# A change to a kernel

A Trainium2 kernel in raw Bass. Each change is traced through the code before it is run; then its result is given, and at the end why.

## The inputs

The reference program's inputs, by name, type and shape:

~~~text
x: float32 [16, 128, 160, 160]
L0_conv_proj_w: float32 [64, 128]
L0_conv_dw1_w3: float32 [64, 1, 3, 3]
L0_conv_dw1_b3: float32 [64]
L0_conv_dw1_w5: float32 [64, 1, 5, 5]
L0_conv_dw1_b5: float32 [64]
L0_conv_dw2_w7: float32 [64, 1, 7, 7]
L0_conv_dw2_b7: float32 [64]
L0_conv_dw2_w9: float32 [64, 1, 9, 9]
L0_conv_dw2_b9: float32 [64]
L0_conv_dw2_w11: float32 [64, 1, 11, 11]
L0_conv_dw2_b11: float32 [64]
L0_conv_att1_w: float32 [2, 64]
L0_conv_att1_b: float32 [2]
L0_conv_att2_w: float32 [3, 64]
L0_conv_att2_b: float32 [3]
L0_conv_sp_w: float32 [2, 2, 7, 7]
L0_conv_sp_b: float32 [2]
~~~

## The kernel

This version passes the check below. Parts that the changes do not touch are left out, as marked.

~~~python
from contextlib import ExitStack
import concourse.bass as bass
from concourse import mybir
ALU = mybir.AluOpType
ACT = mybir.ActivationFunctionType
AX = mybir.AxisListType
F32 = mybir.dt.float32
BF16 = mybir.dt.bfloat16
I32 = mybir.dt.int32
H = W = 160
PIX = H * W
C, C2 = 128, 64
K1 = (3, 5)
K2 = (7, 9, 11)
DIL = 3
Q1 = 4
RIN1, ROUT1 = 32, 28
NB1 = 6
T1 = W // Q1
TO1 = T1 + 1
N1 = NB1 * TO1
J1 = 11
WB1 = 8 * RIN1
NPH = DIL
RPH = 54
PO2 = 82
N2 = NPH * PO2
PADL = 3
PW = W + 2 * PADL
J2 = 13
WB2 = J2 * 64
SHIFTS2 = (0, -1, -2, -3, 1, 2)
RANGE2 = {0: (0, 82), -1: (2, 82), -2: (5, 82), -3: (8, 82), 1: (0, 77), 2: (0, 74)}
G = 4
NG = C2 // G
HROWS = NB1 * ROUT1
CHS = HROWS * W
CHUNK = 800
SUB = CHUNK // 2
FILLS = [(0, 7), (7, 14), (14, 20), (20, 27), (27, 34), (34, 40)]
NF = len(FILLS)
MAP_STEPS = 2 + 2 * C2
MEAN_STEPS, ROUTE_STEPS = 17, 30
NEG = -3.4028235e38
SPB = 40
def conv_block(nc, x, proj_w, w1, b1, w2, b2, att1_w, att1_b, att2_w, att2_b, sp_w, sp_b, out):
    B = x.shape[0]
    ctx = ExitStack()
    with ctx:
        def sb(name, shape, dt=F32):
            return ctx.enter_context(nc.sbuf_tensor(name, shape, dt))
        def sem(name):
            return ctx.enter_context(nc.semaphore(name))
        def dram(name, shape, dt=F32):
            return nc.dram_tensor(name, shape, dt).ap()
        pad1_d = dram("pad1_d", (2 * C2 * J1, 64))
        pad2_d = dram("pad2_d", (3 * C2 * J2, 128))
        padsp_d = dram("padsp_d", (28, 128))
        band1_d = dram("band1_d", (RIN1, 2, C2, J1 * 32))
        band2_d = dram("band2_d", (64, 3, C2, J2 * 64))
        bandsp_d = dram("bandsp_d", (48, 28, 64))
        bias_d = dram("bias_d", (5, C2))
        att_d = dram("att_d", (B, C, CHS))
        map_d = dram("map_d", (B, 4, 168, W))
        gate_d = dram("gate_d", (B, 3, PIX), BF16)
        xs = sb("xs", [128, 2, RIN1, W])
        xr = sb("xr", [128, W, RIN1])
        xp = sb("xp", [128, C2, NB1, T1])
        w1t = sb("w1t", [128, 2, G, WB1])
        w2t = sb("w2t", [128, G, WB2])
        st1 = sb("st1", [128, 2, NB1 * W])
        st2 = sb("st2", [128, 2, 2, NPH * W])
        ph = sb("ph", [128, 2, G, NPH, PW])
        dx = sb("dx", [128, 2, CHUNK])
        da = sb("da", [128, 2, CHUNK])
        gmix = sb("gmix", [128, 1920], BF16)
        gt = gmix[0:3, 0:2 * CHUNK].rearrange("p (a n) -> p a n", a=2)
        gparts = gmix[64:64 + SPB, :].rearrange("p (a n) -> p a n", a=3)
        ones3 = sb("ones3", [3, 128], BF16)
        wsp = sb("wsp", [128, 7, 128])
        acc1 = sb("acc1", [128, 2, N1])
        acc2 = sb("acc2", [128, 2, N2])
# ... lines 83 to 90 left out
        projt = sb("projt", [C, C2])
# ... lines 92 to 98 left out
        part = sb("part", [128, NB1, 6])
        stats = sb("stats", [128, 5, 5])
# ... lines 101 to 107 left out
        psP = [ctx.enter_context(nc.psum_tensor(f"psP{i}", [128, 512], F32)) for i in range(2)]
        ps1 = [ctx.enter_context(nc.psum_tensor(f"psConv1_{i}", [128, 512], F32)) for i in range(2)]
        ps2 = [ctx.enter_context(nc.psum_tensor(f"psConv2_{i}", [128, 512], F32)) for i in range(2)]
        psG = [ctx.enter_context(nc.psum_tensor(f"psGate{i}", [128, 512], F32)) for i in range(2)]
# ... lines 112 to 114 left out
        pad2 = xpf[0:C2, o2:o2 + 3 * J2 * 128].rearrange("p (v j z) -> p v j z", v=3, j=J2)
        o3 = o2 + 3 * J2 * 128
        padsp = xpf[0:1, o3:o3 + 28 * 128].rearrange("p (r z) -> p r z", z=128)
        oS = o3 + 28 * 128
        waits_met = sem("waits_met")
        s_wnat = sem("s_wnat")
        s_padzero = sem("s_padzero")
        s_pad = sem("s_pad")
        s_pad_d = sem("s_pad_d")
        s_band = sem("s_band")
        s_init = sem("s_init")
        s_wsp = sem("s_wsp")
        s_mapzero = sem("s_mapzero")
        x_loaded = [sem(f"x_loaded{i}") for i in range(2)]
        x_zeroed = sem("x_zeroed")
        xr_ready = sem("xr_ready")
        proj_mm = sem("proj_mm")
        proj_evac = sem("proj_evac")
        stats_ready = sem("stats_ready")
        stats_mm = sem("stats_mm")
        route_steps = sem("route_steps")
        pool_ready = sem("pool_ready")
        logits_mm = sem("logits_mm")
        idx_ready = sem("idx_ready")
        bias_loaded = sem("bias_loaded")
        w1_loaded = [sem(f"w1_loaded{i}") for i in range(2)]
        w2_loaded = [sem(f"w2_loaded{i}") for i in range(G)]
        w2_copied = sem("w2_copied")
        ph_loaded = [sem(f"ph_loaded{i}") for i in range(2)]
        ph_copied = sem("ph_copied")
        conv1_mm = sem("conv1_mm")
        conv1_evac = sem("conv1_evac")
        acc1_steps = sem("acc1_steps")
# ... lines 148 to 164 left out
        out_stored = [sem(f"out_stored{i}") for i in range(2)]
        def wait(eng, s, value):
            if isinstance(value, int) and value <= 0:
                return
            eng.wait_ge(s, value)
        def wait_alone(eng, s, value):
            if isinstance(value, int) and value <= 0:
                return
            eng.wait_ge(s, value)
            eng.sem_inc(waits_met)
        def repeat(eng, lo, hi, body, written=0):
            for i in range(lo, min(lo + written, hi)):
                body(i)
            if lo + written < hi:
                with eng.Fori(lo + written, hi) as i:
                    body(i)
        def samples(eng, body):
            body(0, True, False)
            body(1, False, False)
            with eng.Fori(2, B - 1) as s:
                body(s, False, False)
            body(B - 1, False, True)
        def peel(s):
            return 1 if isinstance(s, int) and s < 2 else 0
        def neg_step(ap, count):
            return bass.AP(ap.tensor, ap.offset, [list(ap.ap[0]), [-1, count]])
        def store_maps(eng, s, m):
            wait_alone(eng, nat_ready, s + 1)
            v = nat1[32 * m:32 * m + 28, :].rearrange("p (b w) -> p b w", w=W)
            d = map_d[s, m, 3:3 + 140, :].rearrange("(b i) w -> i b w", i=ROUT1)
            eng.dma_start(d, v[:, 0:5, :]).then_inc(maps_stored[m], 16)
            eng.dma_start(map_d[s, m, 143:163, :], v[0:20, 5, :]).then_inc(maps_stored[m], 16)
            v = nat2[64 * m:64 * m + RPH, :].rearrange("p (r w) -> p r w", w=W)
            d = map_d[s, 2 + m, 3:3 + 159, :].rearrange("(i r) w -> i r w", r=NPH)
            eng.dma_start(d[0:48, :, :], v[0:48, :, :]).then_inc(maps_stored[m], 16)
            eng.dma_start(d[48:53, :, :], v[48:53, :, :]).then_inc(maps_stored[m], 16)
            eng.dma_start(map_d[s, 2 + m, 162:163, :], v[53:54, 0, :]).then_inc(maps_stored[m], 16)
        block = ctx.enter_context(nc.Block())
        @block.sync
        def _(sp):
            with nc.allow_non_contiguous_dma(reason="small weights, once"):
                o = 0
                for w in (*w1, *w2):
                    n = w.shape[2] * w.shape[3]
                    sp.dma_start(wnat[:, o:o + n], w.rearrange("c a h w -> c (a h w)")).then_inc(s_wnat, 16)
                    o += n
                sp.dma_start(spw[:, :], bass.AP(sp_w.tensor, sp_w.offset, [[196, 1], [1, 196]])).then_inc(s_wnat, 16)
                sp.dma_start(projt[:, :], proj_w.rearrange("o c -> c o")).then_inc(s_wnat, 16)
                sp.dma_start(a1t[:, :], att1_w.rearrange("o c -> c o")).then_inc(s_wnat, 16)
                sp.dma_start(a2t[:, :], att2_w.rearrange("o c -> c o")).then_inc(s_wnat, 16)
                for v in range(2):
                    sp.dma_start(b1n[:, v:v + 1], bass.AP(b1[v].tensor, 0, [[1, C2], [1, 1]])).then_inc(s_wnat, 16)
                sp.dma_start(attb[:, 0:2], bass.AP(att1_b.tensor, 0, [[2, 1], [1, 2]])).then_inc(s_wnat, 16)
                sp.dma_start(attb[:, 2:5], bass.AP(att2_b.tensor, 0, [[3, 1], [1, 3]])).then_inc(s_wnat, 16)
                sp.dma_start(spbt[:, :], bass.AP(sp_b.tensor, 0, [[0, 128], [1, 2]])).then_inc(s_wnat, 16)
                for v, b in enumerate((*b1, *b2)):
                    sp.dma_start(bias_d[v:v + 1, :], bass.AP(b.tensor, 0, [[C2, 1], [1, C2]])).then_inc(s_wnat, 16)
            def load_x(s, b):
                jb = s * NB1 + b
                wait(sp, xr_ready, 2 * (jb - 1))
                lo, hi = max(0, ROUT1 * b - 2), min(H, ROUT1 * b + 30)
                i0 = lo - (ROUT1 * b - 2)
                sp.dma_start(xs[:, b % 2, i0:i0 + hi - lo, :], x[s, :, lo:hi, :]).then_inc(x_loaded[b % 2], 16)
            def load_w1(s, g, v1, q):
                wait(sp, conv1_mm, s * 32 + 2 * g - 2)
                for k in range(Q1):
                    src = band1_d[:, v1, bass.ds(g * G, G), (3 - k) * 32:(3 - k) * 32 + WB1]
                    sp.dma_start(w1t[32 * k:32 * k + 32, q, :, :], src).then_inc(w1_loaded[q], 16)
            def load_w2(s, g, v2, cc):
                wait(sp, conv2_mm, s * C2 + G * g + cc - 3)
                sp.dma_start(w2t[0:64, cc, :], band2_d[:, v2, bass.ds(g * G + cc, 1), :].rearrange("i c z -> i (c z)")
                             ).then_inc(w2_loaded[cc], 16)
            def load_phases(s, g, h, q):
                wait(sp, conv2_mm, s * C2 + G * g - G)
                sp.wait_ge(att1_stored[q], 64 * (s * 8 + h + 1))
                for r in range(NPH):
                    for i0, n in ((0, 48), (48, 6 if r == 0 else 5)):
                        src = bass.AP(att_d.tensor, s * (C * CHS) + g * (G * CHS) + (i0 * NPH + r) * W,
                                      [[NPH * W, n], [CHS, G], [1, W]])
                        sp.dma_start(ph[i0:i0 + n, q, :, r, PADL:PADL + W], src).then_inc(ph_loaded[q], 16)
            def load_chunk(sd, g, cp):
                n = sd * NG + g
                wait_alone(sp, gate_stored, 48 * (sd + 1))
                wait(sp, out_stored[cp], 16 * n)
                px = bass.ds((2 * g + cp) * CHUNK, CHUNK)
                xf = x[sd].rearrange("c h w -> c (h w)")
                sp.dma_start(dx[:, cp, :], xf[:, px]).then_inc(d_loaded[cp], 16)
                sp.dma_start(da[:, cp, :], att_d[sd, :, px]).then_inc(d_loaded[cp], 16)
                sp.dma_start(gt[:, cp, :], gate_d[sd, :, px]).then_inc(d_loaded[cp], 16)
            def exchange_maps(s):
                store_maps(sp, s, 0)
                if isinstance(s, int) and s == 0:
                    sp.wait_ge(s_mapzero, 32)
                for m in range(2):
                    wait_alone(sp, maps_stored[m], 80 * (s + 1))
                wait_alone(sp, sp_mm, 2 * s)
                for m in range(2):
                    for k, t in enumerate((mina[:, :, 3:3 + W], minb)):
                        src = bass.AP(map_d.tensor, s * (4 * 168 * W) + (2 * k + m) * 168 * W,
                                      [[W, 48], [SPB * W, 4], [1, W]])
                        sp.dma_start(t[64 * m:64 * m + 48, :, :], src).then_inc(min_loaded, 16)
            for b in range(2):
                load_x(0, b)
            sp.wait_ge(s_pad_d, 48)
            def expand(band, pad, rows, n, width):
                sp.dma_start(bass.AP(band.tensor, 0, [[width, n], [n * width, rows], [1, width]]),
                             bass.AP(pad.tensor, width - 1, [[2 * width, n], [-1, rows], [1, width]])).then_inc(s_band, 16)
            expand(band1_d, pad1_d, RIN1, 2 * C2 * J1, 32)
            expand(bandsp_d, padsp_d, 48, 28, 64)
# ... lines 274 to 281 left out
            sp.wait_ge(s_band, 48)
            def sample(s, first, last):
                wait_alone(sp, idx_ready, s + 1)
                v1 = sp.value_load(idx[0:1, 0:1], min_val=0, max_val=1)
                v2 = sp.value_load(idx[0:1, 1:2], min_val=0, max_val=2)
                load_w1(s, 0, v1, 0)
                load_w1(s, 1, v1, 1)
                wait_alone(sp, conv1_evac, 32 * s)
                wait_alone(sp, acc1_steps, MAP_STEPS * s)
                wait_alone(sp, conv2_evac, 32 * s)
                wait_alone(sp, acc2_steps, MAP_STEPS * s)
                if first:
                    sp.wait_ge(s_wnat, 16 * 19)
                for t, v in ((bias1, v1 * C2), (bias2, v2 * C2 + 2 * C2)):
                    sp.dma_start(t[:, :], bass.AP(bias_d.tensor, v, [[0, 128], [1, C2]])).then_inc(bias_loaded, 16)
                if not first:
                    exchange_maps(s - 1)
# ... lines 299 to 303 left out
                def conv2_loads(g, h, q, last_group=False):
                    load_w2(s, g, v2, 0)
                    load_w2(s, g, v2, 1)
                    load_w2(s, g, v2, 2)
                    if not first:
                        load_chunk(s - 1, g, 0)
                    if not last_group:
                        load_phases(s, g + 1, h + q, 1 - q)
                    load_w2(s, g, v2, 3)
                    if not first:
                        load_chunk(s - 1, g, 1)
                def groups(h):
                    for q in range(2):
                        load_w1(s, 2 * h + 2 + q, v1, q)
                        conv2_loads(2 * h + q, h, q)
# ... lines 319 to 328 left out
                        load_x(s + 1, b)
                conv2_loads(15, 7, 1, last_group=True)
                if last:
                    exchange_maps(s)
            samples(sp, sample)
            for q in range(2):
                sp.wait_ge(att1_stored[q], 512 * B)
                sp.wait_ge(att2_stored[q], 512 * B)
            def last_chunks(g):
                for cp in range(2):
                    load_chunk(B - 1, g, cp)
            repeat(sp, 0, NG, last_chunks)
        @block.gpsimd
        def _(pool):
            nc.gpsimd.memset(xpf[0:C2, 0:oS], 0.0).then_inc(s_padzero, 1)
            nc.gpsimd.memset(xs[:, 0, 0:2, :], 0.0).then_inc(x_zeroed, 1)
            nc.gpsimd.memset(st1[0:4 * B, 0, :], 0.0)
            nc.gpsimd.memset(wsp[:, :, :], 0.0)
            nc.gpsimd.memset(mina[:, :, :], 0.0)
            nc.gpsimd.memset(ones3[:, :], 1.0)
            nc.gpsimd.memset(ph[:, :, :, :, :], 0.0).then_inc(s_init, 1)
            pool.wait_ge(s_init, 1)
            md = map_d.rearrange("b m h w -> (b m) (h w)")
            pool.dma_start(md[:, 0:3 * W], st1[0:4 * B, 0, 0:3 * W]).then_inc(s_mapzero, 16)
            pool.dma_start(md[:, 163 * W:168 * W], st1[0:4 * B, 0, 0:5 * W]).then_inc(s_mapzero, 16)
            def zero_rows(s, b):
                jb = s * NB1 + b
                wait_alone(pool, xr_ready, 2 * (jb - 1))
                rows = slice(0, 2) if b == 0 else slice(H - (ROUT1 * b - 2), RIN1)
                nc.gpsimd.memset(xs[:, b % 2, rows, :], 0.0).then_inc(x_zeroed, 1)
            zero_rows(0, NB1 - 1)
            def store_chunk(sd, g, cp):
                ci = (sd * NG + g) * 2 + cp
                pool.wait_ge(d_done, 2 * ci + 2)
                of = out[sd].rearrange("c h w -> c (h w)")
                pool.dma_start(of[:, bass.ds((2 * g + cp) * CHUNK, CHUNK)], dx[:, cp, :]).then_inc(out_stored[cp], 16)
            def store_gate(s):
                pool.wait_ge(gate_steps, 6 * (s + 1))
                for k in range(3):
                    d = gate_d[s, k, :].rearrange("(b i w) -> i b w", i=SPB, w=W)
                    pool.dma_start(d, gparts[:, k, :].rearrange("p (b w) -> p b w", w=W)).then_inc(gate_stored, 16)
            def store_att2(s, g, q):
                pool.wait_ge(conv2_evac, s * 32 + 2 * g + 2)
                for ch in range(2):
                    for i0, n in ((0, 48), (48, 6)):
                        d = bass.AP(att_d.tensor, s * (C * CHS) + (g * G + C2 + ch) * CHS + i0 * NPH * W,
                                    [[NPH * W, n], [2 * CHS, 2], [1, NPH * W]])
                        pool.dma_start(d, st2[64 * ch + i0:64 * ch + i0 + n, q, :, :]).then_inc(att2_stored[q], 16)
            def sample(s, first, last):
                def group_stores(g, q):
                    if not first:
                        store_chunk(s - 1, g, 0)
                        store_chunk(s - 1, g, 1)
                    store_att2(s, g, q)
                def groups(h):
                    for q in range(2):
                        group_stores(2 * h + q, q)
# ... lines 386 to 399 left out
            def last_chunks(g):
                for cp in range(2):
                    store_chunk(B - 1, g, cp)
            repeat(pool, 0, NG, last_chunks)
            for cp in range(2):
                pool.wait_ge(out_stored[cp], 16 * NG * B)
            pool.wait_ge(s_band, 48)
            pool.wait_ge(gate_stored, 48 * B)
            for q in range(2):
                pool.wait_ge(att1_stored[q], 512 * B)
                pool.wait_ge(att2_stored[q], 512 * B)
        @block.scalar
        def _(act):
            act.wait_ge(s_pad, 3)
            act.dma_start(pad1_d.rearrange("(v c j) z -> c v (j z)", v=2, c=C2),
                          pad1.rearrange("p v j z -> p v (j z)")).then_inc(s_pad_d, 16)
            act.dma_start(padsp_d.rearrange("(a r) z -> a r z", a=1), padsp).then_inc(s_pad_d, 16)
            act.dma_start(pad2_d.rearrange("(v c j) z -> c v (j z)", v=3, c=C2),
                          pad2.rearrange("p v j z -> p v (j z)")).then_inc(s_pad_d, 16)
            act.wait_ge(s_pad_d, 48)
            def evac_proj(s, b2):
                for bb in range(2):
                    b = 2 * b2 + bb
                    for k, (t0, t1) in enumerate(FILLS):
                        n = (s * NB1 + b) * NF + k
                        act.wait_ge(proj_mm, n + 1)
                        dst = xp[:, :, b, t0:t1].rearrange("p c t -> p t c")
                        src = psP[k % 2][:, 0:64 * (t1 - t0)].rearrange("p (t c) -> p t c", c=C2)
                        nc.scalar.activation(dst, src, ACT.Identity).then_inc(proj_evac, 1)
            def evac_conv1(s, g, h, q):
                wait(act, att1_stored[q], 64 * (s * 8 + h))
                for pr in range(2):
                    P = s * 32 + 2 * g + pr
                    act.wait_ge(conv1_mm, P + 1)
                    for ch in range(2):
                        cc = 2 * pr + ch
                        ps = ps1[pr][:, ch * N1:(ch + 1) * N1].rearrange("p (b t) -> p b t", t=TO1)
                        dst = st1[32 * cc:32 * cc + ROUT1, q, :].rearrange("p (b t k) -> p b t k", b=NB1, k=Q1)
                        for k in range(Q1):
                            t0 = 1 if k < 2 else 0
                            ins = nc.scalar.activation(dst[:, :, :, (k + 2) % 4], ps[32 * k:32 * k + ROUT1, :, t0:t0 + T1],
                                                       ACT.Identity, bias=bias1[32 * k:32 * k + ROUT1, bass.ds(g * G + cc, 1)])
                    ins.then_inc(conv1_evac, 1)
                act.wait_ge(conv1_evac, s * 32 + 2 * g + 2)
                for cc in range(G):
                    d = att_d[s, g * G + cc, :].rearrange("(b i w) -> i b w", i=ROUT1, w=W)
                    act.dma_start(d, st1[32 * cc:32 * cc + ROUT1, q, :].rearrange("p (b w) -> p b w", w=W)
                                  ).then_inc(att1_stored[q], 16)
            def evac_conv2(s, g, h, q, last_group=False):
                copy_w2(s, g, 3)
                wait(act, att2_stored[q], 64 * (s * 8 + h))
                for pr in range(2):
                    act.wait_ge(conv2_mm, s * C2 + G * g + 2 * pr + 2)
                    for ch in range(2):
                        ps = ps2[pr][:, ch * N2:(ch + 1) * N2].rearrange("p (r t) -> p r t", t=PO2)
                        dst = st2[64 * ch:64 * ch + RPH, q, pr, :].rearrange("p (r t k) -> p r t k", r=NPH, k=2)
                        for k in range(2):
                            p0 = 2 if k == 0 else 0
                            ins = nc.scalar.activation(dst[:, :, :, 1 - k], ps[64 * k:64 * k + RPH, :, p0:p0 + 80],
                                                       ACT.Identity, bias=bias2[64 * k:64 * k + RPH, bass.ds(g * G + 2 * pr + ch, 1)])
                    ins.then_inc(conv2_evac, 1)
                    if pr == 0 and not last_group:
                        copy_w2(s, g + 1, 0)
# ... lines 463 to 465 left out
            def copy_w2(s, g, cc):
                act.wait_ge(w2_loaded[cc], 16 * (s * NG + g + 1))
                nc.scalar.copy(w2t[64:64 + RPH, cc, 64:WB2], w2t[0:RPH, cc, 0:WB2 - 64]).then_inc(w2_copied, 1)
            def sigmoids(s):
                for hf in range(2):
                    act.wait_ge(sp_mm, 2 * s + hf + 1)
                    if hf == 0:
                        wait(act, gate_steps, 6 * s)
                    for o in range(2):
                        ins = nc.scalar.activation(sg[:, o, 320 * hf:320 * hf + 320], psP[hf][64 * o:64 * o + SPB, 0:320],
                                                   ACT.Sigmoid, bias=spbt[64 * o:64 * o + SPB, o:o + 1])
                    ins.then_inc(sig_done, 1)
            repeat(act, 0, 3, lambda b2: evac_proj(0, b2))
            act.wait_ge(s_mapzero, 32)
            def sample(s, first, last):
                act.wait_ge(bias_loaded, 32 * (s + 1))
                evac_conv1(s, 0, 0, 0)
                evac_conv1(s, 1, 0, 1)
# ... lines 484 to 487 left out
                copy_w2(s, 0, 2)
                def groups(h):
                    for q in range(2):
                        evac_conv1(s, 2 * h + 2 + q, h + 1, q)
                        evac_conv2(s, 2 * h + q, h, q)
                repeat(act, 0, 7, groups, peel(s))
                if not last:
                    act.wait_ge(conv1_mm, 32 * (s + 1))
                    repeat(act, 0, 3, lambda b2: evac_proj(s + 1, b2))
                for q in range(2):
                    evac_conv2(s, 14 + q, 7, q, last_group=(q == 1))
                if last:
                    sigmoids(s)
            samples(act, sample)
            for q in range(2):
                act.wait_ge(att1_stored[q], 512 * B)
                act.wait_ge(att2_stored[q], 512 * B)
        @block.tensor
        def _(pe):
            pe.wait_ge(s_wnat, 16 * 19)
            def project(s, b2):
                for bb in range(2):
                    b = 2 * b2 + bb
                    for k, (t0, t1) in enumerate(FILLS):
                        n = (s * NB1 + b) * NF + k
                        if k % 3 == 0:
                            pe.wait_ge(xr_ready, 2 * (s * NB1 + b) + k // 3 + 1)
                        wait(pe, proj_evac, n - 1)
                        for t in range(t0, t1):
                            lhsT = xr[:, Q1 * t:Q1 * t + Q1, :].rearrange("p q i -> p (q i)")
                            ins = nc.tensor.matmul(psP[k % 2][:, 64 * (t - t0):64 * (t - t0) + 64], lhsT, projt[:, :],
                                                   start=True, stop=True)
                        ins.then_inc(proj_mm, 1)
            def project_all(s):
                repeat(pe, 0, 3, lambda b2: project(s, b2), 1 if isinstance(s, int) and s == 0 else 0)
            def route_stats(s):
                pe.wait_ge(stats_ready, s + 1)
                pe.wait_ge(proj_evac, NB1 * NF * (s + 1))
                nc.tensor.matmul(psP[0][0:C2, 0:25], projt[:, :], stats[:, :, :].rearrange("p r c -> p (r c)"),
                                 start=True, stop=True).then_inc(stats_mm, 1)
            def route_logits(s):
                wait_alone(pe, pool_ready, s + 1)
                for n, (o, m, rhs) in enumerate(((32, 2, a1t), (40, 3, a2t), (48, 3, a2t))):
                    ins = nc.tensor.matmul(psP[0][0:1, o:o + m], pooled[:, n:n + 1], rhs[:, :], start=True, stop=True)
                ins.then_inc(logits_mm, 1)
            def spatial(s):
                pe.wait_ge(min_steps, 3 * (s + 1))
                for hf in range(2):
                    for kw in range(7):
                        ins = nc.tensor.matmul(psP[hf][0:104, 0:320], wsp[0:112, kw, 0:104], mina[0:112, 2 * hf:2 * hf + 2, kw:kw + W],
                                               start=(kw == 0), stop=(kw == 6))
                    ins.then_inc(sp_mm, 1)
            def conv1(s, g, h, q):
                pe.wait_ge(w1_loaded[q], 64 * (s * 8 + h + 1))
                for pr in range(2):
                    wait(pe, acc1_steps, s * MAP_STEPS + 2 + 4 * (2 * g + pr - 1))
                    for ch in range(2):
                        cc = 2 * pr + ch
                        o = ps1[pr][:, ch * N1:(ch + 1) * N1].rearrange("p (b t) -> p b t", t=TO1)
                        rhs = xp[:, bass.ds(g * G + cc, 1), :, :].rearrange("p c b t -> p (c b) t")
                        nc.tensor.matmul(o[:, :, 0:T1], w1t[:, q, cc, 0:128], rhs, start=True, stop=False, skip_group_check=True)
                        ins = nc.tensor.matmul(o[:, :, 1:1 + T1], w1t[:, q, cc, 128:256], rhs, start=False, stop=True,
                                               skip_group_check=True)
                    ins.then_inc(conv1_mm, 1)
            def conv2(s, g, h, q, pr):
                if pr == 0:
                    pe.wait_ge(ph_loaded[q], 96 * (s * 8 + h + 1))
                    pe.wait_ge(ph_copied, s * NG + g + 1)
                wait(pe, acc2_steps, s * MAP_STEPS + 2 + 4 * (2 * g + pr - 1))
                for ch in range(2):
                    cc = 2 * pr + ch
                    pe.wait_ge(w2_loaded[cc], 16 * (s * NG + g + 1))
                    pe.wait_ge(w2_copied, s * C2 + G * g + cc + 1)
                    o = ps2[pr][0:118, ch * N2:(ch + 1) * N2].rearrange("p (r t) -> p r t", t=PO2)
                    for d in SHIFTS2:
                        lo, hi = RANGE2[d]
                        f = PADL + 2 * lo + 6 * d
                        ins = nc.tensor.matmul(o[:, :, lo:hi], w2t[0:118, cc, (5 - 2 * d) * 64:(5 - 2 * d) * 64 + 118],
                                               ph[0:118, q, cc, :, f:f + 2 * (hi - lo) - 1:2],
                                               start=(d == 0), stop=(d == SHIFTS2[-1]), skip_group_check=True)
                    ins.then_inc(conv2_mm, 1)
            def broadcast(sd, g, cp):
                ci = (sd * NG + g) * 2 + cp
                pe.wait_ge(d_loaded[cp], 48 * (sd * NG + g + 1))
                wait(pe, d_done, 2 * ci)
                for sub in range(2):
                    nc.tensor.matmul(psG[sub][:, 0:SUB], ones3[:, :], gt[:, cp, sub * SUB:(sub + 1) * SUB],
                                     start=True, stop=True).then_inc(d_bc, 1)
            project_all(0)
            route_stats(0)
            route_logits(0)
            def sample(s, first, last):
                if first:
                    pe.wait_ge(s_init, 1)
                    pe.wait_ge(s_wsp, 32)
                conv1(s, 0, 0, 0)
                conv1(s, 1, 0, 1)
                if not first:
                    pe.wait_ge(idx_ready, s + 1)
                    spatial(s - 1)
                def group(g, h, q, between=None):
                    for pr in range(2):
                        if not first:
                            broadcast(s - 1, g, pr)
                        if pr == 1 and between is not None:
                            between(s + 1)
                        conv2(s, g, h, q, pr)
                def groups(h):
                    for q in range(2):
                        conv1(s, 2 * h + q + 2, h + 1, q)
                        group(2 * h + q, h, q)
                repeat(pe, 0, 7, groups, peel(s))
                if not last:
                    wait_alone(pe, sig_done, 2 * s)
                    project_all(s + 1)
                group(14, 7, 0, between=None if last else route_stats)
                group(15, 7, 1, between=None if last else route_logits)
                if last:
                    wait(pe, sig_done, 2 * s)
                    spatial(s)
            samples(pe, sample)
            def last_chunks(g):
                for cp in range(2):
                    broadcast(B - 1, g, cp)
            repeat(pe, 0, NG, last_chunks)
        @block.vector
        def _(dve):
# ... lines 615 to 617 left out
            for dst, ks, kmax, z0, jn in ((pad1, K1, 5, 31, 7), (pad2, K2, 11, 68, 11)):
                for v, k in enumerate(ks):
# ... lines 620 to 623 left out
                    o += k * k
                ins.then_inc(s_pad, 1)
            for kh in range(7):
                for i in range(2):
                    ins = nc.vector.tensor_copy(
                        padsp[:, 14 * i:14 * i + 14, 63 - kh].rearrange("p (k o) -> p o k", o=2),
                        spw[:, :].rearrange("p (o i h w) -> p o i h w", o=2, i=2, h=7)[:, :, i, kh, :])
            ins.then_inc(s_pad, 1)
            def take_x(s, b):
                q, jb = b % 2, s * NB1 + b
                dve.wait_ge(x_loaded[q], 16 * (3 * s + b // 2 + 1))
                own = slice(2, 2 + (ROUT1 if b < NB1 - 1 else H - ROUT1 * (NB1 - 1)))
                if b == 0 or b == NB1 - 1:
                    dve.wait_ge(x_zeroed, 2 * s + (1 if b == 0 else 2))
                    r0, i0 = (1, 2) if b == 0 else (3, 20)
                    nc.vector.tensor_reduce(stats[:, r0:r0 + 2, 0], xs[:, q, i0:i0 + 2, :], AX.X, ALU.add)
                    nc.vector.tensor_copy(stats[:, r0:r0 + 2, 1:3], xs[:, q, i0:i0 + 2, 0:2])
                    nc.vector.tensor_copy(stats[:, r0:r0 + 2, 3:5], xs[:, q, i0:i0 + 2, W - 2:W])
                nc.vector.tensor_reduce(part[:, b, 2:4], xs[:, q, own, 0:2].rearrange("p i w -> p w i"), AX.X, ALU.add)
                nc.vector.tensor_reduce(part[:, b, 4:6], xs[:, q, own, W - 2:W].rearrange("p i w -> p w i"), AX.X, ALU.add)
                for hf in range(2):
                    wait(dve, proj_mm, NF * (jb - 1) + 3 * hf + 3)
                    w = slice(hf * 80, hf * 80 + 80)
                    dst = xr[:, w, :].rearrange("p w i -> p i w")
                    nc.vector.tensor_scalar(dst[:, own, :], xs[:, q, own, w], 1.0, None, ALU.mult, ALU.add,
                                            accum_out=part[:, b, hf:hf + 1])
                    if own.stop < ROUT1 + 2:
                        nc.vector.tensor_copy(dst[:, own.stop:ROUT1 + 2, :], xs[:, q, own.stop:ROUT1 + 2, w])
                    nc.vector.tensor_copy(dst[:, 0:2, :], xs[:, q, 0:2, w])
                    nc.vector.tensor_copy(dst[:, ROUT1 + 2:, :], xs[:, q, ROUT1 + 2:, w]).then_inc(xr_ready, 1)
            def stats_total(s):
                dve.wait_ge(xr_ready, 2 * NB1 * (s + 1))
                nc.vector.tensor_reduce(stats[:, 0, 1:5], part[:, :, 2:6].rearrange("p b k -> p k b"), AX.X, ALU.add)
                nc.vector.tensor_reduce(stats[:, 0, 0:1], part[:, :, 0:2], AX.XY, ALU.add).then_inc(stats_ready, 1)
            def stepper(s, n):
                def step(ins):
                    n[0] += 1
                    ins.then_inc(route_steps, 1)
                    dve.wait_ge(route_steps, s * ROUTE_STEPS + n[0])
                return step
            def route_means(s):
                n = [0]
                step = stepper(s, n)
                dve.wait_ge(stats_mm, s + 1)
                step(nc.vector.tensor_copy(psx[:, :, :].rearrange("p r c -> p (r c)"), psP[0][0:C2, 0:25]))
                for dst, src, ax in ((srow, psx, 0), (swin, srow, 1)):
                    def line(t, k):
                        return t[:, k, :] if ax == 0 else t[:, :, k]
                    step(nc.vector.tensor_copy(line(dst, 2), line(src, 0)))
# ... lines 673 to 682 left out
                step(nc.vector.tensor_tensor(pooled[:, 1:3], pooled[:, 1:3], b1n[:, :], ALU.add))
                nc.vector.tensor_scalar(pooled[:, 0:1], psx[:, 0, 0:1], 1.0 / PIX, None, ALU.mult).then_inc(pool_ready, 1)
                assert n[0] == MEAN_STEPS
            def route_indices(s):
# ... lines 687 to 702 left out
                step(nc.vector.tensor_tensor(lg[:, 9:10], lg[:, 23:24], lg[:, 20:21], ALU.add))
                wait(dve, bias_loaded, 32 * s)
                nc.vector.tensor_copy(idx[:, :], lg[:, 8:10]).then_inc(idx_ready, 1)
                assert n[0] == ROUTE_STEPS
            def init_maps(s):
                if not (isinstance(s, int) and s == 0):
                    dve.wait_ge(nat_ready, s)
                for a, steps in ((acc1, acc1_steps), (acc2, acc2_steps)):
                    nc.vector.memset(a[:, 0, :], 0.0).then_inc(steps, 1)
                    nc.vector.memset(a[:, 1, :], NEG).then_inc(steps, 1)
            def update_maps(s, g, pr, which):
# ... lines 714 to 717 left out
                for ch in range(2):
                    src = ps[pr][0:lanes, ch * n:(ch + 1) * n]
                    bb = bias[0:lanes, bass.ds(g * G + 2 * pr + ch, 1)]
                    for m, op in ((0, ALU.add), (1, ALU.max)):
                        k = 2 + 2 * ch + m
                        dve.wait_ge(steps, s * MAP_STEPS + 4 * (2 * g + pr) + k - 1)
                        nc.vector.scalar_tensor_tensor(out=a[0:lanes, m, :], in0=src, scalar=bb, in1=a[0:lanes, m, :],
                                                       op0=ALU.add, op1=op).then_inc(steps, 1)
            def gate_chunk(sd, g, cp):
                ci = (sd * NG + g) * 2 + cp
                dve.wait_ge(d_loaded[cp], 48 * (sd * NG + g + 1))
                for sub in range(2):
                    px = slice(sub * SUB, (sub + 1) * SUB)
                    dve.wait_ge(d_bc, 2 * ci + sub + 1)
                    nc.vector.tensor_tensor(psG[sub][:, 0:SUB], psG[sub][:, 0:SUB], da[:, cp, px], ALU.mult).then_inc(d_mul, 1)
                for sub in range(2):
                    px = slice(sub * SUB, (sub + 1) * SUB)
                    dve.wait_ge(d_mul, 2 * ci + sub + 1)
                    nc.vector.tensor_tensor(dx[:, cp, px], psG[sub][:, 0:SUB], dx[:, cp, px], ALU.add).then_inc(d_done, 1)
            def copy_out_maps(s):
# ... lines 738 to 741 left out
                for m in range(2):
# ... lines 743 to 749 left out
                    for k in range(2):
                        p0 = 2 if k == 0 else 0
                        ins = nc.vector.tensor_copy(d[:, :, :, 1 - k], a[64 * k:64 * k + RPH, :, p0:p0 + 80])
                ins.then_inc(nat_ready, 1)
            def combine_maps(s):
                dve.wait_ge(min_loaded, 64 * (s + 1))
                px = slice(3, 3 + W)
                nc.vector.tensor_tensor(mina[64:112, :, px], mina[64:112, :, px], minb[64:112, :, :], ALU.max).then_inc(min_steps, 1)
                nc.vector.tensor_tensor(mina[0:48, :, px], mina[0:48, :, px], minb[0:48, :, :], ALU.add).then_inc(min_steps, 1)
                dve.wait_ge(min_steps, 3 * s + 2)
                nc.vector.tensor_scalar(mina[0:48, :, px], mina[0:48, :, px], 1.0 / C, None, ALU.mult).then_inc(min_steps, 1)
            def gate(s):
                dve.wait_ge(sig_done, 2 * (s + 1))
                wait(dve, gate_stored, 48 * s)
                nc.vector.tensor_tensor(sg[:, 0, :], sg[:, 0, :], sg[:, 1, :], ALU.add).then_inc(gate_steps, 1)
                for k in range(3):
                    dve.wait_ge(gate_steps, 6 * s + 2 * k + 1)
                    nc.vector.tensor_copy(gparts[:, k, :], sg[:, k % 2, :]).then_inc(gate_steps, 1)
                    if k < 2:
                        dve.wait_ge(gate_steps, 6 * s + 2 * k + 2)
                        nc.vector.tensor_tensor(sg[:, 1 - k % 2, :], sg[:, k % 2, :], gparts[:, k, :],
                                                ALU.subtract).then_inc(gate_steps, 1)
            def copy_phases(s, g, h, q):
                dve.wait_ge(ph_loaded[q], 96 * (s * 8 + h + 1))
                nc.vector.tensor_copy(ph[64:64 + RPH, q, :, :, 0:W].rearrange("p c r w -> p (c r) w"),
                                      ph[0:RPH, q, :, :, PADL:PADL + W].rearrange("p c r w -> p (c r) w")
                                      ).then_inc(ph_copied, 1)
# ... lines 777 to 781 left out
            def sample(s, first, last):
# ... lines 783 to 790 left out
                copy_phases(s, 0, 0, 0)
                def group(g, h, q, conv1_too=True, last_group=False, between=None):
                    if not first:
                        gate_chunk(s - 1, g, 0)
                    if conv1_too:
                        for pr in range(2):
                            update_maps(s, g + 2, pr, 1)
                    if not first:
                        gate_chunk(s - 1, g, 1)
                    update_maps(s, g, 0, 2)
                    if not last_group:
                        copy_phases(s, g + 1, h + q, 1 - q)
                    if between is not None:
                        between(s + 1)
                    update_maps(s, g, 1, 2)
                def groups(h):
                    for q in range(2):
                        group(2 * h + q, h, q)
                repeat(dve, 0, 3, groups, peel(s))
                if not last:
                    take_x(s + 1, 0)
                repeat(dve, 3, 7, groups)
                if not last:
                    for b in range(1, NB1):
                        take_x(s + 1, b)
                    stats_total(s + 1)
                group(14, 7, 0, conv1_too=False, between=None if last else route_means)
                group(15, 7, 1, conv1_too=False, last_group=True, between=None if last else route_indices)
                copy_out_maps(s)
                if last:
                    combine_maps(s)
                    gate(s)
            samples(dve, sample)
            def last_chunks(g):
                for cp in range(2):
                    gate_chunk(B - 1, g, cp)
            repeat(dve, 0, NG, last_chunks)
_INS = ['x', 'L0_conv_proj_w', 'L0_conv_dw1_w3', 'L0_conv_dw1_b3', 'L0_conv_dw1_w5', 'L0_conv_dw1_b5',
        'L0_conv_dw2_w7', 'L0_conv_dw2_b7', 'L0_conv_dw2_w9', 'L0_conv_dw2_b9', 'L0_conv_dw2_w11', 'L0_conv_dw2_b11',
        'L0_conv_att1_w', 'L0_conv_att1_b', 'L0_conv_att2_w', 'L0_conv_att2_b', 'L0_conv_sp_w', 'L0_conv_sp_b']
def kernel(**inputs):
# ... lines 832 to 837 left out
    for name in _INS:
        v = _np.ascontiguousarray(inputs[name])
        arrays[f"in_{name}_dram"] = v
        a[name.replace("L0_conv_", "")] = nc.dram_tensor(f"in_{name}_dram", v.shape, _mybir.dt.from_np(v.dtype),
                                                         kind="ExternalInput").ap()
    x = a["x"]
    out = nc.dram_tensor("out_0_dram", tuple(inputs["x"].shape), F32, kind="ExternalOutput").ap()
# ... lines 845 to 850 left out
~~~

## The check

Each version is built for the chip and then run in the instruction-level simulator with its race detector on. The run must end, and the outputs must be finite and agree with the reference within bounds. A version can fail by a data race, a semaphore race, a deadlock, NaN or inf, wrong values, a read of memory that it has not written, or a refusal by the build. The simulator fills memory that was never written with NaN and refuses most reads of bytes that still belong to an earlier tile.

## Change 1, to the kernel above

~~~diff
--- before.py
+++ after.py
@@ -37,8 +37,9 @@
 CHS = HROWS * W
 CHUNK = 800
 SUB = CHUNK // 2
-FILLS = [(0, 7), (7, 14), (14, 20), (20, 27), (27, 34), (34, 40)]
-NF = len(FILLS)
+NF = 5
+FW = 16
+WH = W // 2
 MAP_STEPS = 2 + 2 * C2
 MEAN_STEPS, ROUTE_STEPS = 17, 30
 NEG = -3.4028235e38
@@ -64,7 +65,8 @@
         map_d = dram("map_d", (B, 4, 168, W))
         gate_d = dram("gate_d", (B, 3, PIX), BF16)
         xs = sb("xs", [128, 2, RIN1, W])
-        xr = sb("xr", [128, W, RIN1])
+        xc = sb("xc", [128, WH, RIN1])
+        ident = sb("ident", [128, 128])
         xp = sb("xp", [128, C2, NB1, T1])
         w1t = sb("w1t", [128, 2, G, WB1])
         w2t = sb("w2t", [128, G, WB2])
@@ -127,7 +129,11 @@
         s_mapzero = sem("s_mapzero")
         x_loaded = [sem(f"x_loaded{i}") for i in range(2)]
         x_zeroed = sem("x_zeroed")
-        xr_ready = sem("xr_ready")
+        x_summed = sem("x_summed")
+        xc_ready = sem("xc_ready")
+        turn_mm = sem("turn_mm")
+        ident_zero = sem("ident_zero")
+        ident_ready = sem("ident_ready")
         proj_mm = sem("proj_mm")
         proj_evac = sem("proj_evac")
         stats_ready = sem("stats_ready")
@@ -221,7 +227,8 @@
                     sp.dma_start(bias_d[v:v + 1, :], bass.AP(b.tensor, 0, [[C2, 1], [1, C2]])).then_inc(s_wnat, 16)
             def load_x(s, b):
                 jb = s * NB1 + b
-                wait(sp, xr_ready, 2 * (jb - 1))
+                wait_alone(sp, x_summed, jb - 1)
+                wait(sp, proj_mm, NF * (jb - 1))
                 lo, hi = max(0, ROUT1 * b - 2), min(H, ROUT1 * b + 30)
                 i0 = lo - (ROUT1 * b - 2)
                 sp.dma_start(xs[:, b % 2, i0:i0 + hi - lo, :], x[s, :, lo:hi, :]).then_inc(x_loaded[b % 2], 16)
@@ -341,6 +348,10 @@
         @block.gpsimd
         def _(pool):
             nc.gpsimd.memset(xpf[0:C2, 0:oS], 0.0).then_inc(s_padzero, 1)
+            nc.gpsimd.memset(ident[:, :], 0.0).then_inc(ident_zero, 1)
+            pool.wait_ge(ident_zero, 1)
+            nc.gpsimd.affine_select(ident[:, :], ident[:, :], [[-1, 128]], ALU.not_equal, 1.0, base=0,
+                                    channel_multiplier=1).then_inc(ident_ready, 1)
             nc.gpsimd.memset(xs[:, 0, 0:2, :], 0.0).then_inc(x_zeroed, 1)
             nc.gpsimd.memset(st1[0:4 * B, 0, :], 0.0)
             nc.gpsimd.memset(wsp[:, :, :], 0.0)
@@ -353,7 +364,8 @@
             pool.dma_start(md[:, 163 * W:168 * W], st1[0:4 * B, 0, 0:5 * W]).then_inc(s_mapzero, 16)
             def zero_rows(s, b):
                 jb = s * NB1 + b
-                wait_alone(pool, xr_ready, 2 * (jb - 1))
+                wait_alone(pool, x_summed, jb - 1)
+                wait_alone(pool, proj_mm, NF * (jb - 1))
                 rows = slice(0, 2) if b == 0 else slice(H - (ROUT1 * b - 2), RIN1)
                 nc.gpsimd.memset(xs[:, b % 2, rows, :], 0.0).then_inc(x_zeroed, 1)
             zero_rows(0, NB1 - 1)
@@ -420,11 +432,11 @@
             def evac_proj(s, b2):
                 for bb in range(2):
                     b = 2 * b2 + bb
-                    for k, (t0, t1) in enumerate(FILLS):
+                    for k in range(NF):
                         n = (s * NB1 + b) * NF + k
-                        act.wait_ge(proj_mm, n + 1)
-                        dst = xp[:, :, b, t0:t1].rearrange("p c t -> p t c")
-                        src = psP[k % 2][:, 0:64 * (t1 - t0)].rearrange("p (t c) -> p t c", c=C2)
+                        act.wait_ge(turn_mm, n + 1)
+                        dst = xp[:, :, b, :].rearrange("p c (v t) -> p v c t", v=2)[:, :, :, 4 * k:4 * k + 4]
+                        src = ps1[(bb + k) % 2][:, :].rearrange("p (t v c) -> p v c t", t=4, v=2)
                         nc.scalar.activation(dst, src, ACT.Identity).then_inc(proj_evac, 1)
             def evac_conv1(s, g, h, q):
                 wait(act, att1_stored[q], 64 * (s * 8 + h))
@@ -505,24 +517,42 @@
         @block.tensor
         def _(pe):
             pe.wait_ge(s_wnat, 16 * 19)
-            def project(s, b2):
-                for bb in range(2):
-                    b = 2 * b2 + bb
-                    for k, (t0, t1) in enumerate(FILLS):
-                        n = (s * NB1 + b) * NF + k
-                        if k % 3 == 0:
-                            pe.wait_ge(xr_ready, 2 * (s * NB1 + b) + k // 3 + 1)
-                        wait(pe, proj_evac, n - 1)
-                        for t in range(t0, t1):
-                            lhsT = xr[:, Q1 * t:Q1 * t + Q1, :].rearrange("p q i -> p (q i)")
-                            ins = nc.tensor.matmul(psP[k % 2][:, 64 * (t - t0):64 * (t - t0) + 64], lhsT, projt[:, :],
-                                                   start=True, stop=True)
-                        ins.then_inc(proj_mm, 1)
+            def project(s, b, k):
+                n = (s * NB1 + b) * NF + k
+                if k == 0:
+                    pe.wait_ge(x_loaded[b % 2], 16 * (3 * s + b // 2 + 1))
+                    if b == 0 or b == NB1 - 1:
+                        pe.wait_ge(x_zeroed, 2 * s + (1 if b == 0 else 2))
+                wait(pe, xc_ready, n - 1)
+                for v in range(2):
+                    w0 = v * WH + FW * k
+                    ins = nc.tensor.matmul(psP[(b + k) % 2][64 * v:64 * v + 64, :], projt[:, :], xs[:, b % 2, :, w0:w0 + FW],
+                                           start=True, stop=True)
+                ins.then_inc(proj_mm, 1)
+            def turn(s, b, k):
+                n = (s * NB1 + b) * NF + k
+                pe.wait_ge(xc_ready, n + 1)
+                wait(pe, proj_evac, n - 1)
+                for t in range(4):
+                    lhsT = xc[:, FW * k + 4 * t:FW * k + 4 * t + 4, :].rearrange("p w i -> p (w i)")
+                    ins = nc.tensor.transpose(ps1[(b + k) % 2][:, 128 * t:128 * t + 128], lhsT, ident[:, :])
+                ins.then_inc(turn_mm, 1)
             def project_all(s):
-                repeat(pe, 0, 3, lambda b2: project(s, b2), 1 if isinstance(s, int) and s == 0 else 0)
+                if isinstance(s, int) and s == 0:
+                    pe.wait_ge(ident_ready, 1)
+                else:
+                    pe.wait_ge(acc1_steps, MAP_STEPS * s)
+                    pe.wait_ge(conv1_evac, 32 * s)
+                fills = [(b, k) for b in range(NB1) for k in range(NF)]
+                project(s, *fills[0])
+                for (b, k), (bn, kn) in zip(fills[:-1], fills[1:]):
+                    project(s, bn, kn)
+                    turn(s, b, k)
+                turn(s, *fills[-1])
             def route_stats(s):
                 pe.wait_ge(stats_ready, s + 1)
                 pe.wait_ge(proj_evac, NB1 * NF * (s + 1))
+                pe.wait_ge(xc_ready, NB1 * NF * (s + 1))
                 nc.tensor.matmul(psP[0][0:C2, 0:25], projt[:, :], stats[:, :, :].rearrange("p r c -> p (r c)"),
                                  start=True, stop=True).then_inc(stats_mm, 1)
             def route_logits(s):
@@ -641,20 +671,17 @@
                     nc.vector.tensor_copy(stats[:, r0:r0 + 2, 3:5], xs[:, q, i0:i0 + 2, W - 2:W])
                 nc.vector.tensor_reduce(part[:, b, 2:4], xs[:, q, own, 0:2].rearrange("p i w -> p w i"), AX.X, ALU.add)
                 nc.vector.tensor_reduce(part[:, b, 4:6], xs[:, q, own, W - 2:W].rearrange("p i w -> p w i"), AX.X, ALU.add)
-                for hf in range(2):
-                    wait(dve, proj_mm, NF * (jb - 1) + 3 * hf + 3)
-                    w = slice(hf * 80, hf * 80 + 80)
-                    dst = xr[:, w, :].rearrange("p w i -> p i w")
-                    nc.vector.tensor_scalar(dst[:, own, :], xs[:, q, own, w], 1.0, None, ALU.mult, ALU.add,
-                                            accum_out=part[:, b, hf:hf + 1])
-                    if own.stop < ROUT1 + 2:
-                        nc.vector.tensor_copy(dst[:, own.stop:ROUT1 + 2, :], xs[:, q, own.stop:ROUT1 + 2, w])
-                    nc.vector.tensor_copy(dst[:, 0:2, :], xs[:, q, 0:2, w])
-                    nc.vector.tensor_copy(dst[:, ROUT1 + 2:, :], xs[:, q, ROUT1 + 2:, w]).then_inc(xr_ready, 1)
+                nc.vector.tensor_reduce(part[:, b, 0:1], xs[:, q, own, :], AX.XY, ALU.add).then_inc(x_summed, 1)
+                for k in range(NF):
+                    n = jb * NF + k
+                    dve.wait_ge(proj_mm, n + 1)
+                    wait(dve, turn_mm, n - NF + 1)
+                    nc.vector.tensor_copy(xc[:, FW * k:FW * k + FW, :].rearrange("p w i -> p i w"),
+                                          psP[(b + k) % 2][:, :].rearrange("p (i w) -> p i w", w=FW)).then_inc(xc_ready, 1)
             def stats_total(s):
-                dve.wait_ge(xr_ready, 2 * NB1 * (s + 1))
+                dve.wait_ge(x_summed, NB1 * (s + 1))
                 nc.vector.tensor_reduce(stats[:, 0, 1:5], part[:, :, 2:6].rearrange("p b k -> p k b"), AX.X, ALU.add)
-                nc.vector.tensor_reduce(stats[:, 0, 0:1], part[:, :, 0:2], AX.XY, ALU.add).then_inc(stats_ready, 1)
+                nc.vector.tensor_reduce(stats[:, 0, 0:1], part[:, :, 0], AX.X, ALU.add).then_inc(stats_ready, 1)
             def stepper(s, n):
                 def step(ins):
                     n[0] += 1
@@ -806,12 +833,9 @@
                 def groups(h):
                     for q in range(2):
                         group(2 * h + q, h, q)
-                repeat(dve, 0, 3, groups, peel(s))
+                repeat(dve, 0, 7, groups, peel(s))
                 if not last:
-                    take_x(s + 1, 0)
-                repeat(dve, 3, 7, groups)
-                if not last:
-                    for b in range(1, NB1):
+                    for b in range(NB1):
                         take_x(s + 1, b)
                     stats_total(s + 1)
                 group(14, 7, 0, conv1_too=False, between=None if last else route_means)
~~~

### Trace

1. The diff, hunk by hunk.
 - Constants: `FILLS` goes; `NF = 5`, `FW = 16`, `WH = 80`.
 - SBUF: `xr` (20480 bytes per partition) is replaced by `xc` (10240) and `ident` (512), so the total shrinks.
 - Semaphores: `xr_ready` is replaced by `x_summed`, `xc_ready`, `turn_mm`, `ident_zero` and `ident_ready`.
 - `load_x` and `zero_rows`: they wait on `x_summed` and `proj_mm`.
 - Pool: it builds `ident`.
 - ACT: `evac_proj` waits on `turn_mm` and reads `ps1`.
 - PE: `project` uses `projt` as weights into `psP`; `turn` transposes `xc` into `ps1`; `project_all` is unrolled. `route_stats` gains a wait.
 - DVE: `take_x` sums, then copies `psP` to `xc`; `stats_total` reads one column. All `take_x(s + 1, b)` move behind the seven group trips.

2. Shapes of `project`. The output `psP[...][64 * v:64 * v + 64, :]` has 512 fp32 columns, one bank; `projt` is [128, 64]; the moving operand is 32 × 16 = 512 elements. The two halves start at partitions 0 and 64, separate quadrants, so the second `start=True` does not clear the first half's bits (the Trainium skill's PSUM page limits the clear to the quadrants written). A 2-D output with a 3-D moving operand also occurs in `spatial`, 320 against 2 × 160. Legal.

3. Does the pixel mapping survive? `psP` column is 16·i + w, and the DVE source view `"p (i w)"` with w=16 agrees. `xc` holds (w, i) at partition 64v + c. Four columns of w give 128 entries (q, i), so `turn` writes row 32q + i and column 128t + 64v + c. The ACT view `(t v c)` matches. Pixel w = 80v + 16k + 4t + q belongs to old group t = 20v + 4k + t, which is the destination `(v t)` slice `4k:4k+4`. For k = 0..4 this fills 20 per half, all 40. At k=4, v=1, t=3 the group is 39, the last. Correct.

4. Slots of `psP`. n = 30s + 5b + k has parity (b+k)%2. `project` n waits `xc_ready >= n - 1`, so copies 0..n−2 are over, including the last user of that bank. The DVE copy waits `proj_mm >= n + 1`. n=0 and n=1 wait for nothing; n=2 waits 1; n=29 waits 28. PE meanwhile writes the other bank. No conflict.

5. Slots of `ps1` and `xc`. `turn` n waits `xc_ready >= n + 1` and `proj_evac >= n - 1`; ACT waits `turn_mm >= n + 1` and takes `(bb + k) % 2`, equal to (b+k)%2 since b = 2·b2 + bb. Slot k of `xc` was last read by turn n−5, and `wait(dve, turn_mm, n - NF + 1)` asks for n−4 completed turns, exactly through n−5. Closed.

6. Can `turn` overwrite conv1 results still being read? `project_all(s+1)` waits `acc1_steps >= 130(s+1)`, the 2 + 16·8 steps of sample s, and `conv1_evac >= 32(s+1)`. Both readers are finished. In reverse, conv1 of the next sample follows `route_stats`, which waits `proj_evac >= 30(s+1)` under its own s. The transposes leave bits set, but conv1's first matmul has `start=True` and clears the bank, so the edge column 40 is overwritten by the second matmul as intended.

7. Other users of `psP`. `route_stats` writes `psP[0]` after the new `xc_ready` wait for all 30 copies. `project_all(1)` writes `psP[0]` after DVE has read the logits: those reads precede sample 0's map updates in DVE order, and `acc1_steps >= 130` covers them. Sigmoid reads are covered by `wait_alone(pe, sig_done, 2 * s)`. The `xc_ready` wait before the first `project` adds nothing needed.

8. `xs` lifetimes. For jb, `load_x` waits `x_summed >= jb - 1` and `proj_mm >= 5(jb - 1)`. At jb=2 these are 1 and 5, thus band 0 is summed and projected. At jb=6 they are 5 and 25, covering band 4. All DVE reads of `xs` stand before the increment of `x_summed`, in a strict FIFO queue. Zeroed rows: band 5 loads rows 0..21 and zeroes 22..31, so the 32-row matmul reads no stale rows; PE waits `x_zeroed` at 2s+1 and 2s+2, and `x_loaded` at 16(3s + b//2 + 1). Because the next load on that semaphore waits for the earlier band's consumers, two increments on it do not overlap.

9. `ident`. The zero memset increments `ident_zero`, Pool waits for it, then `affine_select` writes 1.0 where p − j = 0. The intervening wait satisfies the Trainium skill's warning that consecutive Pool instructions are no barrier between cores. PE waits `ident_ready` before the first turn, and nothing else writes `ident`. An fp32 transpose into fp32 PSUM is allowed.

10. Sums. `part[:, b, 0:1]` takes `AX.XY` over own rows, 28 or 20 for band 5. `part[:, :, 0]` has six values, and index 1 is no longer read. `stats_total` waits `x_summed >= 6(s+1)`. `AX.XY` with a one-column output was in the removed line too. Only summation order changes.

11. Deadlock in the pipeline? PE order is p0, p1, t0, p2, t1. p1 needs nothing, t0 needs DVE copy 0, p2 needs copy 0, t2 needs evacuation 0. ACT reaches `evac_proj(0)` after its pad DMAs, which depend on DVE pad work rather than on PE. At the end, the final `turn` follows all projects. No cycle.

12. Deadlock across samples? DVE moves to `take_x(s+1, 0)` after group 13, when PE has issued conv1 up to group 15 and enters `project_all`. ACT reaches `evac_proj` after `evac_conv2` of group 13, which copies weights of group 14. So SP must load those weights before it blocks on `load_x(s+1, 2)`, now waiting for five fills of band 0; formerly that wait needed only the early `take_x`. The lines placing the first `load_x(s+1, ...)` calls are left out. The printed loop ends before `conv2_loads(15, ...)`, which is the right side; loads of bands 0 and 1 wait only on the preceding sample, so their own waits do not block SP. Whether band 2 stands behind the group 14 loads cannot be read.

13. `zero_rows(s+1, 5)` waits for bands up to 3 summed and projected. Its old wait likewise reached band 3 through `xr_ready`, and that already depended on projection of band 2, hence on the same phase of PE. Its position is left out, but it gains no dependence on group 14.

14. Weighing. No printed line yields a race, wrong mapping, unwritten read or illegal operand. The riskiest new access is `turn` writing the conv1 banks, closed by the `acc1_steps` and `conv1_evac` waits before and by `route_stats`' `proj_evac` wait after. The residual doubt is a deadlock from the unseen place of `load_x(s+1, 2)`. The forecast is a pass.

Verdict before the run: it passes the check (chance of passing: 72 in 100).

### Result

The version passed the check. It also gave the right result on a Trainium2 chip.

## Why change 1 passed

A near version deadlocked:

~~~text
DeadlockException: Deadlock detected!
simulate(): machine quiescent with 5 timeline(s) still parked — deadlock:
  Core 0: PE waits for DVE, DVE waits for PE.
  The program has branches, so an instruction said to be still to come may never run.
  Core 0: PE is stuck at I-18996 (FusedRegOps, just before kernel.py:578): acc1_steps (Sem138) is 66 and must be >= 70. DVE I-13595 (TensorScalarPtr, kernel.py:751) would add 1, but comes 15 instructions after I-13562, where DVE is stuck; 181 more instructions would add to it.
[cut]
~~~

From that version to this one:

~~~diff
--- before.py
+++ after.py
@@ -228,5 +228,5 @@
             def load_x(s, b):
                 jb = s * NB1 + b
-                wait(sp, x_summed, jb - 1)
+                wait_alone(sp, x_summed, jb - 1)
                 wait(sp, proj_mm, NF * (jb - 1))
                 lo, hi = max(0, ROUT1 * b - 2), min(H, ROUT1 * b + 30)
@@ -834,10 +834,7 @@
                     for q in range(2):
                         group(2 * h + q, h, q)
-                repeat(dve, 0, 3, groups, peel(s))
+                repeat(dve, 0, 7, groups, peel(s))
                 if not last:
-                    take_x(s + 1, 0)
-                repeat(dve, 3, 7, groups)
-                if not last:
-                    for b in range(1, NB1):
+                    for b in range(NB1):
                         take_x(s + 1, b)
                     stats_total(s + 1)
~~~

The easiest place to break is the first `take_x(s + 1, 0)` on the Vector queue. After this change it holds `dve.wait_ge(proj_mm, n + 1)`, and fill n = 30(s+1) is issued only in `project_all(s + 1)`, behind PE's seven group trips. Those trips need `acc1_steps` from the same Vector queue. `repeat(dve, 0, 7, groups, peel(s))` before any `take_x` breaks the circle: groups 0 to 13 update conv1 maps up to group 15, which supplies both the conv1 waits and `pe.wait_ge(acc1_steps, MAP_STEPS * s)` in `project_all`.

The near version took band 0 after three trips. Its sample-0 count then stands at 2 + 4·16 = 66, groups 0 to 7. PE passes conv1 of group 8 (its second pair needs 66) and stops at group 9, first pair, needing 2 + 4·17 = 70. That is the message's 66 against 70. The message does not name the Vector wait; likely it is `proj_mm`. In the kernel before the change the early call was safe, since its `proj_mm` waits ask only for fills of the previous band, already issued.

The rule comes from the code: an in-order queue must not wait for PE work that lies behind PE's wait on that queue's later increments. Whether `wait_alone` in `load_x` matters alone was not run.

The trace in hindsight. The forecast was right. Step 12 comes closest to the deciding fact: it places `take_x(s+1, 0)` "after group 13, when PE has issued conv1 up to group 15". It then follows the SP loads and does not ask what the old place after three trips would have done, while step 14 calls the conv1 banks the riskiest access. Steps 7, 12 and 13 lean partly on left-out lines: where `route_indices` runs for sample 0, and where `load_x(s+1, 2)` and `zero_rows` stand. The simulator pass and the right chip result settle the open doubt of step 12: that load does not deadlock.

To carry over. When a load or copy step hoisted early into an in-order engine's loop starts to consume another engine's output, check that the producer's position does not wait for increments the consumer issues only later; count both queues at the hoisted place.
